# Moving the transposed row-maximum tile to the PSUM bank shared by V and the spread inverse, with the TensorE and ScalarE step orders and waits changed to match

A Trainium2 kernel in raw Bass, reviewed for correctness before it was run.

## The reference

~~~python
import numpy as np
import jax
import jax.numpy as jnp
def _softmax(x, axis=-1):
    return jax.nn.softmax(x, axis=axis)
def _gelu(x):
    return jax.nn.gelu(x, approximate=True)
def _silu(x):
    return jax.nn.silu(x)
def _sigmoid(x):
    return jax.nn.sigmoid(x)
def _layernorm(x, axis=-1, eps=1e-05):
    m = jnp.mean(x, axis=axis, keepdims=True)
    v = jnp.var(x, axis=axis, keepdims=True)
    return (x - m) / jnp.sqrt(v + eps)
def _scatter_add(tgt, idx, src, axis=0):
    return tgt.at[idx].add(src)
def _segment_sum(src, seg, n):
    return jax.ops.segment_sum(src, seg, n)
kernel_name = 'mk_conv_preact_d1_conv_nchw256_r2_e9e849'
def setup_inputs(seed: int=0):
    np.random.seed(seed)
    _w = jnp.asarray
    def _rec_inputs():
        import jax
        import jax.numpy as jnp
        _gk = jax.random.key(seed)
        x = -8.268e-05 + 0.9999 * jax.random.normal(jax.random.fold_in(_gk, 1), (4, 128, 112, 112), jnp.float32)
        return x
    x = _rec_inputs()
    def _L0_conv_setup():
        import jax, jax.numpy as jnp
        import numpy as np
        WS = 7
        HEADS = 8
        SHIFT = WS // 2
        key = jax.random.key(seed)
        k1, k2, k3 = jax.random.split(key, 3)
        B, C, H, W = (4, 128, 112, 112)
        x = jax.random.normal(k1, (B, C, H, W), dtype=jnp.float32)
        w_qkv = jax.random.normal(k2, (3 * C, C), dtype=jnp.float32) * (1.0 / np.sqrt(C))
        b_qkv = jax.random.normal(k3, (3 * C,), dtype=jnp.float32) * 0.02
        return {'x': x, 'w_qkv': w_qkv, 'b_qkv': b_qkv}
    _L0_conv_all = _L0_conv_setup()
    _L0_conv_in = {k: v for k, v in _L0_conv_all.items() if k in ('w_qkv', 'b_qkv')}
    del _L0_conv_all
    return {'x': x, 'L0_conv_w_qkv': _L0_conv_in['w_qkv'], 'L0_conv_b_qkv': _L0_conv_in['b_qkv']}
def reference(x, L0_conv_w_qkv, L0_conv_b_qkv):
    import jax
    import jax.numpy as jnp
    def _L0_conv_ref(x, w_qkv, b_qkv):
        import jax, jax.numpy as jnp
        import numpy as np
        WS = 7
        HEADS = 8
        SHIFT = WS // 2
        B, C, H, W = x.shape
        hd = C // HEADS
        Hn, Wn = (H // WS, W // WS)
        xs = jnp.roll(x, (-SHIFT, -SHIFT), axis=(-2, -1))
        qkv = jnp.einsum('bchw,oc->bohw', xs, w_qkv) + b_qkv[None, :, None, None]
        w = qkv.reshape(B, 3, HEADS, hd, Hn, WS, Wn, WS)
        w = jnp.transpose(w, (1, 0, 4, 6, 2, 5, 7, 3))
        w = w.reshape(3, B, Hn, Wn, HEADS, WS * WS, hd)
        q, k, v = (w[0], w[1], w[2])
        scale = 1.0 / np.sqrt(hd)
        scores = jnp.einsum('bxyhqd,bxyhkd->bxyhqk', q, k) * scale
        attn = jax.nn.softmax(scores, axis=-1)
        out = jnp.einsum('bxyhqk,bxyhkd->bxyhqd', attn, v)
        out = out.reshape(B, Hn, Wn, HEADS, WS, WS, hd)
        out = jnp.transpose(out, (0, 3, 6, 1, 4, 2, 5))
        out = out.reshape(B, C, H, W)
        out = jnp.roll(out, (SHIFT, SHIFT), axis=(-2, -1))
        return out
    def _gn(v, G=32, eps=1e-05):
        B_, C_, H_, W_ = v.shape
        g = v.reshape(B_, G, C_ // G, H_, W_)
        m = jnp.mean(g, axis=(2, 3, 4), keepdims=True)
        s = jnp.var(g, axis=(2, 3, 4), keepdims=True)
        return ((g - m) / jnp.sqrt(s + eps)).reshape(v.shape)
    def _ln_c(v, eps=1e-06):
        m = jnp.mean(v, axis=1, keepdims=True)
        s = jnp.var(v, axis=1, keepdims=True)
        return (v - m) / jnp.sqrt(s + eps)
    def _ln_t(v, eps=1e-05):
        m = jnp.mean(v, axis=-1, keepdims=True)
        s = jnp.var(v, axis=-1, keepdims=True)
        return (v - m) / jnp.sqrt(s + eps)
    def _to_tokens(v):
        B_, C_, H_, W_ = v.shape
        return v.reshape(B_, C_, H_ * W_).transpose(0, 2, 1)
    def _from_tokens(t, like):
        B_, C_, H_, W_ = like.shape
        return t.transpose(0, 2, 1).reshape(B_, C_, H_, W_)
    x = x + _L0_conv_ref(_gn(x), L0_conv_w_qkv, L0_conv_b_qkv)
    return x
_drawn_inputs = setup_inputs
def setup_inputs(seed=0):
    import zlib
    import numpy as np
    out = dict(_drawn_inputs(seed))
    spreads = {}
    factors = {}
    for name, (base, spread) in spreads.items():
        noise = np.random.default_rng([zlib.crc32(name.encode()), seed]).standard_normal(out[name].shape)
        drawn = base * np.exp(spread * noise) if base else spread * noise
        out[name] = jnp.asarray(drawn.astype(out[name].dtype))
    for name, factor in factors.items():
        out[name] = (out[name] * factor).astype(out[name].dtype)
    return out
~~~

## The kernel before

This version passed the check below.

Parts that the change does not touch are left out, as marked.

~~~python
import numpy as np
import concourse.bass as bass
from concourse import mybir
from contextlib import ExitStack
B, C, H, W = 4, 128, 112, 112
WS, SHIFT, HEADS, GN_GROUPS = 7, 3, 8, 32
HD = C // HEADS
PER = C // GN_GROUPS
EPS = 1e-5
TOK = WS * WS
BANDS = H // WS
NW = W // WS
GW = NW // 2
GT = GW * TOK
HP = HEADS // 2
PC = 2 * HD
QP = TOK + 1
ROWS2 = 2 * QP
PITCH = 64
PAIRS = GW // 2
BAND = WS * W
SLOTS = 2 * BANDS
GROUPS = B * BANDS * 2
STAT = 448
CHUNKS = H * W // STAT
Q_LEN = GW * ROWS2
Q_PAD = 128 - ROWS2
PIECES = 7
NEWTON = 3
X_SCALE, W_SCALE = 2.0, 64.0
R_SCALE = 64.0
def window_attention(nc, x, w_qkv, b_qkv, out):
    f32, f16, bf16, i32 = mybir.dt.float32, mybir.dt.float16, mybir.dt.bfloat16, mybir.dt.int32
    ALU, ACT, AX = mybir.AluOpType, mybir.ActivationFunctionType, mybir.AxisListType
# ... lines 35 to 37 left out
    with ctx:
        def sb(name, shape, dt=f32):
            return ctx.enter_context(nc.sbuf_tensor(name, shape, dt))
        def sem(name):
            return ctx.enter_context(nc.semaphore(name))
        image = sb("image", [C, SLOTS * BAND])
        xn = sb("xn", [C, GW, TOK])
        xn_hi, xn_lo = sb("xn_hi", [C, 2, GW, PITCH], f16), sb("xn_lo", [C, 2, GW, PITCH], f16)
        k32 = sb("k32", [C, GT])
        k_hi, k_lo = sb("k_hi", [C, 2, GW, PITCH], f16), sb("k_lo", [C, 2, GW, PITCH], f16)
        q_halves = sb("q_halves", [C, 2, GW, QP], f16)
        q_masks = sb("q_masks", [C, 2, 2 * Q_LEN + Q_PAD], f16)
        neg_max = sb("neg_max", [ROWS2, 2, HP, GW])
        neg_halves = sb("neg_halves", [ROWS2, HP, 32], bf16)
        neg_rows = sb("neg_rows", [C, ROWS2], bf16)
        probs_t = sb("probs_t", [C, HP, PAIRS, ROWS2])
        v_rows = sb("v_rows", [C, 2, PAIRS, C])
        inv32 = sb("inv32", [C, TOK])
        inv_hi, inv_rows = sb("inv_hi", [C, TOK], f16), sb("inv_rows", [C, TOK], f16)
        even_out = sb("even_out", [C, 2, PAIRS, TOK])
        summed = sb("summed", [C, GW, TOK])
        mixed = sb("mixed", [C, 2, GW, TOK])
        stage = sb("stage", [C, 2 * BAND])
        w_nat = sb("w_nat", [C, 3, C])
        w_t = sb("w_t", [C, 3, C])
        w_hi, w_lo = sb("w_hi", [C, 3, C], f16), sb("w_lo", [C, 3, C], f16)
        bias = sb("bias", [C, 3])
        bias_line = sb("bias_line", [PC + 1, C])
        bias_rows = sb("bias_rows", [C, C], f16)
        ones_rows = sb("ones_rows", [C, 2, PITCH], f16)
        ident = sb("ident", [C, C])
        ident16 = sb("ident16", [C, ROWS2], bf16)
        even_odd = sb("even_odd", [C, 2])
        window_of = sb("window_of", [C, GW])
        slot_of = sb("slot_of", [C, GW])
        row_side = sb("row_side", [C, 2])
        same_head = sb("same_head", [C, 2, C])
        own_head = sb("own_head", [C, C])
        pick_window = sb("pick_window", [C, GW, PITCH], bf16)
        pick_head = sb("pick_head", [C, GW, C], f16)
        sum_rows = sb("sum_rows", [C, PAIRS, 2, 2, GW, 2])
        low_rows = sb("low_rows", [C, 1])
        size = sb("size", [C, 3])
        size_b = sb("size_b", [C, 3])
        size_all = sb("size_all", [C, 3])
        fit = sb("fit", [C, 3])
        q_bias, k_bias = sb("q_bias", [C, 1]), sb("k_bias", [C, 1])
        v_scale = sb("v_scale", [C, 2])
        exp_scale = sb("exp_scale", [C, 1])
        stats = sb("stats", [C, CHUNKS, 6])
        mean_blk, var_blk = sb("mean_blk", [C, 32]), sb("var_blk", [C, 32])
        mean_row, var_row = sb("mean_row", [C, 32]), sb("var_row", [C, 32])
        work_a, work_b = sb("work_a", [C, 32]), sb("work_b", [C, 32])
        g_sum, g_var, rs, rs_t = (sb(n, [C, 8]) for n in ("g_sum", "g_var", "rs", "rs_t"))
        half_bits = sb("half_bits", [C, 8], i32)
        agg = sb("agg", [C, 2])
        mean_c, rstd_c = sb("mean_c", [C, 32]), sb("rstd_c", [C, 32])
        shift_c = sb("shift_c", [C, 1])
        psum = ctx.enter_context(nc.psum_tensor("psum", [128, 8, 512], f32))
        ROW_BANKS, COL_BANKS, OUT_BANKS = slice(0, 2), (slice(6, 8), slice(2, 4)), slice(6, 8)
        NEG_BANK, SUM_BANK, QK_BANK, V_BANK, INV_BANK = 0, 3, 4, 5, 5
        PLACE = [w // 2 + PAIRS * (w % 2) for w in range(GW)]
        SPARE_SUM = slice(PAIRS * ROWS2, PAIRS * ROWS2 + TOK)
        SPARE = slice(PAIRS * ROWS2, (PAIRS + 1) * ROWS2)
        loaded0 = [sem(f"loaded_first_{n}") for n in range(PIECES)]
        loaded = [None] + [sem(f"loaded_image_{b}") for b in range(1, B)]
        w_loaded, stored = sem("w_loaded"), sem("stored")
        consts, sized, fitted = sem("consts"), sem("sized"), sem("fitted")
        line_loaded, line_ready = sem("line_loaded"), sem("line_ready")
        ident_made, copies_made, picks_found, picks_made = (sem(n) for n in ("ident_made", "copies_made", "picks_found", "picks_made"))
        w_transposed, w_scaled, w_split, scales_ready = (sem(n) for n in ("w_transposed", "w_scaled", "w_split", "scales_ready"))
        pool_chain, dve_chain, agg_chain = sem("pool_chain"), sem("dve_chain"), sem("agg_chain")
        stats_done, norm_ready = sem("stats_done"), sem("norm_ready")
        waited, waited_sp, waited_pe = sem("waited"), sem("waited_sp"), sem("waited_pe")
        xn_ready, x_high, x_split = sem("xn_ready"), sem("x_high"), sem("x_split")
        k_mm, q_mm, v_mm = sem("k_mm"), sem("q_mm"), sem("v_mm")
        k_evac, k_high, k_split = sem("k_evac"), sem("k_high"), sem("k_split")
        q_high, q_low, q_masked = sem("q_high"), sem("q_low"), sem("q_masked")
        row_mm = [sem("row_mm_0"), sem("row_mm_1")]
        max_done = [sem("max_done_0"), sem("max_done_1")]
        neg_high, neg_split, neg_mm, neg_ready = (sem(n) for n in ("neg_high", "neg_split", "neg_mm", "neg_ready"))
        col_mm = sem("col_mm")
        exp_done = [sem("exp_done_0"), sem("exp_done_1")]
        v_evac, sum_mm, out_mm = sem("v_evac"), sem("sum_mm"), sem("out_mm")
        inv_done, inv_high, inv_split, inv_mm = (sem(n) for n in ("inv_done", "inv_high", "inv_split", "inv_mm"))
        even_done, join_done, mixed_done, add_done = (sem(n) for n in ("even_done", "join_done", "mixed_done", "add_done"))
        def wait(engine, semaphore, count):
            if not isinstance(count, int) or count > 0:
                engine.wait_ge(semaphore, count)
        def in_windows(flat, first, n):
            rows = flat.rearrange("p (r c) -> p r c", c=W)[:, :, first:first + n * WS]
            return rows.rearrange("p r (w c) -> p w r c", c=WS)
        def pieces(half):
            if half == 0:
                return [(0, GW, 0, WS, SHIFT)]
            first = SHIFT + GW * WS
            return [(0, GW - 1, 0, WS, first), (GW - 1, 1, 0, WS - SHIFT, W - (WS - SHIFT)), (GW - 1, 1, WS - SHIFT, SHIFT, 0)]
        def token_view(tokens, piece):
            w0, n, c0, nc_, _ = piece
            return tokens[:, w0:w0 + n, :].rearrange("p w (r c) -> p w r c", c=WS)[:, :, :, c0:c0 + nc_]
        def pixel_view(flat, piece):
            w0, n, c0, nc_, first = piece
            if n > 1:
                return in_windows(flat, first, n)
            rows = flat.rearrange("p (r c) -> p r c", c=W)[:, :, first:first + nc_]
            return rows.rearrange("p r (w c) -> p w r c", c=nc_)
        block = ctx.enter_context(nc.Block())
        @block.sync
        def _(sp):
            sp.dma_start(w_nat[:, :, :], w_qkv.rearrange("(j o) c -> o j c", j=3)).then_inc(w_loaded, 16)
            sp.dma_start(bias[:, :], b_qkv.rearrange("(j o) -> o j", j=3), allow_slow_non_contiguous=True).then_inc(w_loaded, 16)
            def load_rows(b, row, n, semaphore, slot_row):
                sp.dma_start(image[:, slot_row * W:(slot_row + n) * W],
# ... lines 151 to 160 left out
            def store_band(b, y):
                t = b * BANDS + y
                sp.wait_ge(add_done, 2 * t + 2)
                sp.sem_inc(waited_sp, 1)
                at = (y & 1) * BAND
                top = (WS - SHIFT) * W
# ... lines 167 to 178 left out
            def wait_stored(b, y):
                sp.wait_ge(stored, 32 * (b * BANDS + y) + 32)
                sp.sem_inc(waited_sp, 1)
            for b in range(2):
                with sp.Fori(0, BANDS) as y:
# ... lines 184 to 191 left out
        def live(g):
            return not isinstance(g, int) or 0 <= g < GROUPS
        @block.gpsimd
        def _(pool):
# ... lines 196 to 216 left out
            pool.wait_ge(consts, 17)
            for a in range(PAIRS):
                for e in range(2):
                    nc.gpsimd.memset(sum_rows[0:TOK, a, e, :, 2 * a, e], 1.0 / R_SCALE).then_inc(consts, 1)
# ... lines 221 to 223 left out
            pool.wait_ge(consts, 27)
            for a in range(PAIRS):
                for e in range(2):
                    nc.gpsimd.memset(sum_rows[PITCH:PITCH + TOK, a, e, :, 2 * a + 1, e], 1.0 / R_SCALE).then_inc(consts, 1)
# ... lines 228 to 230 left out
            def split_x(g, par):
                pool.wait_ge(xn_ready, g + 1)
                wait(pool, v_mm, g - 1)
                pool.sem_inc(waited, 1)
                nc.gpsimd.tensor_scalar(xn_hi[:, par, :, 0:TOK], xn[:, :, :], 1.0, 0.0, ALU.mult, ALU.add).then_inc(x_high, 1)
                pool.wait_ge(x_high, g + 1)
                nc.gpsimd.tensor_tensor(xn_lo[:, par, :, 0:TOK], xn[:, :, :], xn_hi[:, par, :, 0:TOK],
                                        ALU.subtract).then_inc(x_split, 1)
            def split_k(g, par):
                pool.wait_ge(k_evac, g + 1)
                wait(pool, col_mm, g - 1)
                pool.sem_inc(waited, 1)
                k = k32[:, :].rearrange("p (w k) -> p w k", k=TOK)
                nc.gpsimd.tensor_scalar(k_hi[:, par, :, 0:TOK], k, 1.0, 0.0, ALU.mult, ALU.add).then_inc(k_high, 1)
                pool.wait_ge(k_high, g + 1)
                nc.gpsimd.tensor_tensor(k_lo[:, par, :, 0:TOK], k, k_hi[:, par, :, 0:TOK], ALU.subtract).then_inc(k_split, 1)
            def split_max(g, par):
                pool.wait_ge(max_done[0], g + 1)
                pool.wait_ge(max_done[1], g + 1)
                wait(pool, neg_mm, g)
                pool.sem_inc(waited, 1)
                nc.gpsimd.tensor_scalar(neg_halves[:, :, 0:GW], neg_max[:, par, :, :], 1.0, 0.0, ALU.mult,
                                        ALU.add).then_inc(neg_high, 1)
# ... lines 254 to 256 left out
            def add_image(g, t, half):
                pool.wait_ge(mixed_done, g + 2)
                if half == 0:
                    wait(pool, stored, 32 * (t - 1))
                pool.sem_inc(waited, 1)
                at, st = (t & (SLOTS - 1)) * BAND, (t & 1) * BAND
                for piece in pieces(half):
# ... lines 264 to 273 left out
                    add_image(g - 3, n - 2 + par, 1 - par)
                if live(g + 2):
                    split_x(g + 2, par)
            for g in range(-2, 4):
                step(g, g // 2, g & 1)
            with pool.Fori(2, GROUPS // 2 - 1) as n:
                step(2 * n, n, 0)
                step(2 * n + 1, n, 1)
            for g in range(GROUPS - 2, GROUPS + 3):
                step(g, g // 2, g & 1)
        @block.scalar
        def _(act):
            act.wait_ge(ident_made, 1)
            nc.scalar.copy(ident16[:, :], ident[:, 0:ROWS2]).then_inc(copies_made, 1)
            act.wait_ge(picks_found, 1)
            nc.scalar.copy(pick_window[:, :, 0:TOK], window_of[:, :, None].broadcast_to([C, GW, TOK])).then_inc(picks_made, 1)
            act.wait_ge(fitted, 1)
            act.wait_ge(w_transposed, 1)
            for w in (w_hi, w_t):
                for n in range(3):
                    nc.scalar.activation(w[:, n, :], psum[:, QK_BANK, n * C:(n + 1) * C], ACT.Identity,
                                         scale=fit[:, n:n + 1]).then_inc(w_scaled, 1)
            act.wait_ge(picks_found, 2)
            for w in range(GW):
                nc.scalar.activation(pick_head[:, w, :], own_head[:, :], ACT.Identity,
                                     scale=slot_of[:, w:w + 1]).then_inc(picks_made, 1)
            def normalise(g, t, half):
                wait(act, x_split, g)
                at = (t & (SLOTS - 1)) * BAND
                for piece in pieces(half):
                    last = nc.scalar.activation(token_view(xn, piece), pixel_view(image[:, bass.ds(at, BAND)], piece),
                                                ACT.Identity, bias=shift_c[:, 0:1], scale=rstd_c[:, 0:1])
                last.then_inc(xn_ready, 1)
            def evac_k(g):
                act.wait_ge(k_mm, g + 1)
                wait(act, k_split, g)
                nc.scalar.activation(k32[:, :], psum[:, QK_BANK, 0:GT], ACT.Identity, bias=k_bias[:, 0:1]).then_inc(k_evac, 1)
            def evac_q(g):
                act.wait_ge(q_mm, g + 1)
                wait(act, q_masked, g)
                nc.scalar.activation(q_halves[:, 0, :, 0:TOK], psum[:, QK_BANK, 0:GT].rearrange("p (w q) -> p w q", q=TOK),
                                     ACT.Identity, bias=q_bias[:, 0:1]).then_inc(q_high, 1)
            def evac_neg(g):
                act.wait_ge(neg_mm, g + 1)
                wait(act, col_mm, g)
                nc.scalar.copy(neg_rows[:, :], psum[:, NEG_BANK, SPARE]).then_inc(neg_ready, 1)
            def exp(g, u):
                act.wait_ge(col_mm, g + 1)
                wait(act, out_mm, g)
                nc.scalar.activation(probs_t[:, 2 * u:2 * u + 2, :, :].rearrange("p h a q -> p h (a q)"),
                                     psum[:, COL_BANKS[u], 0:PAIRS * ROWS2], ACT.Exp, scale=exp_scale[:, 0:1]).then_inc(exp_done[u], 1)
            def evac_v(g, par):
                act.wait_ge(v_mm, g + 1)
                wait(act, out_mm, g - 1)
                nc.scalar.copy(v_rows[:, par, :, :].rearrange("p a d -> p (a d)"), psum[:, V_BANK, :]).then_inc(v_evac, 1)
            def high_inverse(g):
                act.wait_ge(inv_done, g + 1)
                wait(act, inv_split, g)
                nc.scalar.copy(inv_hi[:, :], inv32[:, :]).then_inc(inv_high, 1)
            def evac_even(g):
                act.wait_ge(out_mm, g + 1)
                wait(act, join_done, g + 1)
                even = psum[:, OUT_BANKS, :].rearrange("p s (a q) -> p s a q", a=PAIRS)[:, :, :, 0:TOK]
                nc.scalar.activation(even_out[:, :, :, :], even, ACT.Identity, scale=v_scale[:, 0:1]).then_inc(even_done, 1)
            def step(g, n, par):
                if live(g):
                    evac_k(g)
                if live(g + 2):
                    normalise(g + 2, n + 1, par)
                if live(g - 2):
                    high_inverse(g - 2)
                if live(g - 1):
                    evac_neg(g - 1)
                if live(g - 2):
                    evac_even(g - 2)
                if live(g):
                    evac_v(g, par)
                if live(g + 1):
                    evac_q(g + 1)
                if live(g - 1):
                    exp(g - 1, 0)
                    exp(g - 1, 1)
            act.wait_ge(norm_ready, 1)
            step(-2, -1, 0)
            act.wait_ge(scales_ready, 1)
            for g in range(-1, 4):
                step(g, g // 2, g & 1)
            with act.Fori(2, BANDS - 1) as n:
                step(2 * n, n, 0)
                step(2 * n + 1, n, 1)
            for b in range(1, B):
                act.wait_ge(norm_ready, b + 1)
                with act.Fori(b * BANDS - 1, (b + 1) * BANDS - 1) as n:
                    step(2 * n, n, 0)
                    step(2 * n + 1, n, 1)
            for g in range(GROUPS - 2, GROUPS + 2):
                step(g, g // 2, g & 1)
        @block.vector
        def _(dve):
            chained = [0]
            def chain(instruction):
                chained[0] += 1
                instruction.then_inc(dve_chain, 1)
                dve.wait_ge(dve_chain, chained[0])
            dve.sem_inc(join_done, 1)
            dve.sem_inc(mixed_done, 1)
            chain(nc.vector.memset(mean_blk[:, :], 0.0))
            chain(nc.vector.memset(var_blk[:, :], 0.0))
            chain(nc.vector.memset(xn_hi[:, :, :, TOK:PITCH], 0.0))
            chain(nc.vector.memset(xn_lo[:, :, :, TOK:PITCH], 0.0))
            chain(nc.vector.memset(pick_window[:, :, TOK:PITCH], 0.0))
            dve.wait_ge(w_loaded, 32)
            chain(nc.vector.tensor_reduce(size[:, :], w_nat[:, :, :], AX.X, ALU.add, apply_absolute_value=True))
            chain(nc.vector.tensor_reduce(size_b[:, :], bias[:, :].rearrange("p (j o) -> p j o", o=1), AX.X, ALU.add,
                                          apply_absolute_value=True))
            nc.vector.tensor_tensor(size[:, :], size[:, :], size_b[:, :], ALU.add).then_inc(sized, 1)
            dve.wait_ge(ident_made, 1)
            chain(nc.vector.tensor_reduce(even_odd[:, :], ident[:, :].rearrange("p (h e d) -> p e h d", e=2, d=HD), AX.XY, ALU.add))
            chain(nc.vector.tensor_reduce(window_of[:, :], ident[:, :].rearrange("p (h t w) -> p t w h", t=4, w=GW)[:, 0], AX.X,
                                          ALU.add))
            chain(nc.vector.tensor_reduce(work_b[:, 0:GW], ident[:, :].rearrange("p (h t w) -> p t w h", t=4, w=GW)[:, 1], AX.X,
                                          ALU.add))
            nc.vector.tensor_tensor(window_of[:, :], window_of[:, :], work_b[:, 0:GW], ALU.add).then_inc(picks_found, 1)
            slots = ident[:, :].rearrange("p (c t w e) -> p t w c e", c=HP, t=2, e=2)
# ... lines 398 to 411 left out
            def work_out_scales():
# ... lines 413 to 421 left out
                dve.wait_ge(consts, 35)
                for row in (slice(0, 1), slice(PC, PC + 1)):
                    chain(nc.vector.tensor_scalar(bias_line[row, :], bias_line[row, :], fit[row, 2:3], X_SCALE, ALU.mult, ALU.mult))
                    last = nc.vector.tensor_copy(bias_rows[row, :], bias_line[row, :])
                chain(last)
                row = slice(PC, PC + 1)
                nc.vector.tensor_tensor(bias_rows[row, :], bias_line[row, :], bias_rows[row, :], ALU.subtract).then_inc(line_ready, 1)
            def take_stats(at, chunk):
# ... lines 430 to 467 left out
            def offer(b):
                wait(dve, xn_ready, b * 2 * BANDS)
                scatter_groups()
                nc.vector.scalar_tensor_tensor(shift_c[:, :], mean_c[:, 0:1], -1.0, rstd_c[:, 0:1], ALU.mult,
                                               ALU.mult).then_inc(norm_ready, 1)
            def low_q(g):
                dve.wait_ge(q_high, g + 1)
                nc.vector.scalar_tensor_tensor(q_halves[:, 1, :, 0:TOK], psum[:, QK_BANK, 0:GT].rearrange("p (w q) -> p w q", q=TOK),
                                               q_bias[:, 0:1], q_halves[:, 0, :, 0:TOK], ALU.add, ALU.subtract).then_inc(q_low, 1)
            def mask_q(g, par):
                dve.wait_ge(q_low, g + 1)
                wait(dve, col_mm, g - 1)
                both = q_masks[:, par, 0:2 * Q_LEN].rearrange("p (n e q) -> p n e q", e=2, q=QP)
                for e in range(2):
# ... lines 482 to 484 left out
            def maximum(g, par, j):
                dve.wait_ge(row_mm[j], g + 1)
                wait(dve, neg_split, g - 1)
                nc.vector.tensor_reduce(neg_max[:, par, 2 * j:2 * j + 2, :], psum[0:ROWS2, ROW_BANKS, 0:GT]
                                        .rearrange("p h (w k) -> p h w k", k=TOK), AX.X, ALU.max, negate=True).then_inc(max_done[j], 1)
            def invert(g):
                dve.wait_ge(sum_mm, g + 1)
                nc.vector.reciprocal(inv32[:, :], psum[:, SUM_BANK, SPARE_SUM]).then_inc(inv_done, 1)
            def low_inverse(g):
                dve.wait_ge(inv_high, g + 1)
                wait(dve, inv_mm, g)
                nc.vector.scalar_tensor_tensor(inv_rows[:, :], inv_hi[:, :], low_rows[:, 0:1], inv32[:, :],
                                               ALU.mult, ALU.add).then_inc(inv_split, 1)
            def join(g):
                dve.wait_ge(even_done, g + 1)
                wait(dve, mixed_done, g + 1)
                odd = psum[:, OUT_BANKS, :].rearrange("p s (a q) -> p (s a) q", a=PAIRS)[:, :, QP:QP + TOK]
                last = nc.vector.scalar_tensor_tensor(summed[:, :, :], odd, v_scale[:, 1:2], even_out[:, :, :, :].rearrange("p s a q -> p (s a) q"),
                                                      ALU.mult, ALU.add)
                last.then_inc(join_done, 1)
            def scale_rows(g, par):
                dve.wait_ge(inv_mm, g + 1)
                dve.wait_ge(join_done, g + 2)
                wait(dve, add_done, g - 1)
                nc.vector.tensor_tensor(mixed[:, par, :, :].rearrange("p (a s) q -> p s a q", s=2),
                                        psum[:, INV_BANK, 0:GT].rearrange("p (s a q) -> p s a q", s=2, q=TOK),
                                        summed[:, :, :].rearrange("p (s a) q -> p s a q", s=2), ALU.mult).then_inc(mixed_done, 1)
            def step(g, n, par, chunks=(), image_at=None, first=None, before=None, after=None):
                if first:
# ... lines 514 to 535 left out
            def two_steps(n, chunk=None, image_at=None):
                step(2 * n, n, 0, () if chunk is None else (chunk,), image_at)
                step(2 * n + 1, n, 1, () if chunk is None else (chunk + 1,), image_at)
            def change_image(b):
                n = b * BANDS - 3
# ... lines 541 to 544 left out
            for n in range(PIECES):
                if n == PIECES // 2:
                    pick_heads()
                if n == PIECES - 2:
                    fit_weights()
                dve.wait_ge(loaded0[n], 16 if n < PIECES - 1 else 32)
                for chunk in range(n * CHUNKS // PIECES, (n + 1) * CHUNKS // PIECES):
                    take_stats(chunk * STAT, chunk)
# ... lines 553 to 566 left out
            for b in (1, 2):
                change_image(b)
                at = ((b + 1) % 2) * BANDS * BAND
                first = b * BANDS - 1
                for n in range(4):
                    dve.wait_ge(loaded[b + 1], 32 * -(-(2 * n + 2) * STAT // BAND))
                    two_steps(first + n, 2 * n, at)
                dve.wait_ge(loaded[b + 1], 32 * BANDS)
                with dve.Fori(4, CHUNKS // 2) as n:
                    two_steps(n + first, 2 * n, at)
            change_image(B - 1)
            with dve.Fori((B - 1) * BANDS - 1, GROUPS // 2 - 1) as n:
                two_steps(n)
            for g in range(GROUPS - 2, GROUPS + 2):
                step(g, g // 2, g & 1)
        @block.tensor
        def _(pe):
            pe.wait_ge(w_loaded, 32)
            pe.wait_ge(ident_made, 1)
            for j in range(3):
                last = nc.tensor.transpose(psum[:, QK_BANK, j * C:(j + 1) * C], w_nat[:, j, :], ident[:, :])
            last.then_inc(w_transposed, 1)
            pe.wait_ge(w_scaled, 6)
            pe.wait_ge(w_split, 1)
            pe.wait_ge(consts, 35)
            pe.wait_ge(copies_made, 1)
            pe.wait_ge(picks_made, GW + 1)
            products = ((w_hi, xn_hi), (w_hi, xn_lo), (w_lo, xn_hi))
            def project_k(g, par):
                pe.wait_ge(q_low, g + 1)
                for n, (w, xs) in enumerate(products):
                    last = nc.tensor.matmul(psum[:, QK_BANK, 0:GT], w[:, 1, :], xs[:, par, :, 0:TOK], start=n == 0, stop=n == 2)
                last.then_inc(k_mm, 1)
            def project_q(g, par):
                pe.wait_ge(x_split, g + 1)
                wait(pe, k_evac, g)
                for n, (w, xs) in enumerate(products):
                    last = nc.tensor.matmul(psum[:, QK_BANK, 0:GT], w[:, 0, :], xs[:, par, :, 0:TOK], start=n == 0, stop=n == 2)
                last.then_inc(q_mm, 1)
            def project_v(g, par):
                if isinstance(g, int) and g == 0:
                    pe.wait_ge(line_ready, 1)
                wait(pe, v_evac, g)
                wait(pe, mixed_done, g - 1)
                nc.tensor.matmul(psum[:, V_BANK, :].rearrange("p (a d) -> p a d", a=PAIRS), ones_rows[:, :, :].rearrange("p s k -> p (s k)"),
                                 bias_rows[:, None, :].broadcast_to([C, PAIRS, C]), start=True, stop=False, skip_group_check=True)
                for a in range(PAIRS):
                    for n, (wv, xs) in enumerate(products):
                        last = nc.tensor.matmul(psum[:, V_BANK, a * C:(a + 1) * C],
                                                xs[:, par, 2 * a:2 * a + 2, :].rearrange("p w k -> p (w k)"),
                                                wv[:, 2, :], start=False, stop=n == 2, skip_group_check=True)
                last.then_inc(v_mm, 1)
            def row_scores(g, par, j):
                if j == 0:
                    pe.wait_ge(q_masked, g + 1)
                    pe.wait_ge(k_split, g + 1)
                    wait(pe, neg_ready, g)
                wait(pe, max_done[1 - j], g + j)
                for w in range(GW):
                    for n, (low, k) in enumerate(((0, k_hi), (0, k_lo), (Q_LEN, k_hi))):
                        for h in (2 * j, 2 * j + 1):
                            rows = slice(h * PC, (h + 1) * PC)
                            last = nc.tensor.matmul(psum[:, ROW_BANKS.start + h - 2 * j, w * TOK:(w + 1) * TOK],
                                                    q_masks[rows, par, low + w * ROWS2:low + w * ROWS2 + 128], k[rows, par, w, 0:TOK],
                                                    start=n == 0, stop=n == 2, skip_group_check=True)
                last.then_inc(row_mm[j], 1)
            def turn_max(g):
                pe.wait_ge(neg_split, g + 1)
                nc.tensor.matmul(psum[:, NEG_BANK, SPARE], neg_halves[:, :, :].rearrange("p h r -> p (h r)"), ident16[0:ROWS2, :],
                                 start=True, stop=True, skip_group_check=True).then_inc(neg_mm, 1)
            def column_scores(g, par):
                wait(pe, exp_done[1], g)
                wait(pe, inv_done, g)
                wait(pe, join_done, g + 1)
                for a in range(PAIRS):
                    for n, (k, low) in enumerate(((k_hi, 0), (k_lo, 0), (k_hi, Q_LEN))):
                        for s in range(2):
                            w, side = 2 * a + s, slice(PITCH * s, PITCH * (s + 1))
                            for h in range(HP):
                                rows = slice(h * PC, (h + 1) * PC)
                                nc.tensor.matmul(psum[side, COL_BANKS[h // 2].start + h % 2, a * ROWS2:(a + 1) * ROWS2], k[rows, par, w, :],
                                                 q_masks[rows, par, low + w * ROWS2:low + (w + 1) * ROWS2],
                                                 start=a == 0 and n == 0, stop=False, skip_group_check=True)
                pe.wait_ge(neg_ready, g + 1)
                for a in range(PAIRS):
                    for h in range(HP):
                        rows = slice(h * PC, (h + 1) * PC)
                        last = nc.tensor.matmul(psum[:, COL_BANKS[h // 2].start + h % 2, a * ROWS2:(a + 1) * ROWS2],
                                                pick_window[rows, 2 * a:2 * a + 2, :].rearrange("p w k -> p (w k)"),
                                                neg_rows[rows, :], start=False, stop=True, skip_group_check=True)
                last.then_inc(col_mm, 1)
            def sum_keys(g):
                pe.wait_ge(exp_done[0], g + 1)
                pe.wait_ge(exp_done[1], g + 1)
                for a in range(PAIRS):
                    for e in range(2):
                        for c in range(HP):
                            last = nc.tensor.matmul(psum[c * PC:(c + 1) * PC, SUM_BANK, SPARE_SUM],
                                                    sum_rows[:, a, e, :, :, :].rearrange("p t w s -> p (t w s)"),
                                                    probs_t[:, c, a, e * QP:e * QP + TOK],
                                                    start=a + e == 0, stop=a + e == PAIRS, skip_group_check=True)
                last.then_inc(sum_mm, 1)
            def weigh(g, par):
                pe.wait_ge(v_evac, g + 1)
                wait(pe, join_done, g + 1)
                pe.sem_inc(waited_pe, 1)
                for a in range(PAIRS):
                    for c in range(HP):
                        for s in range(2):
                            side = slice(PITCH * s, PITCH * (s + 1))
                            last = nc.tensor.matmul(psum[c * PC:(c + 1) * PC, OUT_BANKS.start + s, a * C:a * C + ROWS2],
                                                    v_rows[side, par, a, c * PC:(c + 1) * PC], probs_t[side, c, a, :],
                                                    start=True, stop=True, skip_group_check=True)
                last.then_inc(out_mm, 1)
            def spread_inverse(g, after_v=True):
                pe.wait_ge(inv_split, g + 1)
                if after_v:
                    pe.wait_ge(v_evac, g + 3)
                else:
                    pe.wait_ge(mixed_done, g + 1)
                for w in range(GW):
                    last = nc.tensor.matmul(psum[:, INV_BANK, PLACE[w] * TOK:(PLACE[w] + 1) * TOK], pick_head[:, w, :], inv_rows[:, :],
                                            start=True, stop=True, skip_group_check=True)
                last.then_inc(inv_mm, 1)
            def step(g, par):
                if live(g):
                    project_v(g, par)
                if live(g - 2):
                    sum_keys(g - 2)
                if live(g - 1):
                    turn_max(g - 1)
                if live(g - 2):
                    weigh(g - 2, par)
                if live(g + 1):
                    project_q(g + 1, 1 - par)
                if live(g):
                    row_scores(g, par, 0)
                if live(g - 2):
                    spread_inverse(g - 2, live(g))
                if live(g - 1):
                    column_scores(g - 1, 1 - par)
                if live(g):
                    row_scores(g, par, 1)
                if live(g + 1):
                    project_k(g + 1, 1 - par)
            for g in range(-1, 2):
                step(g, g & 1)
            with pe.Fori(1, GROUPS // 2 - 1) as n:
                step(2 * n, 0)
                step(2 * n + 1, 1)
            for g in range(GROUPS - 2, GROUPS + 2):
                step(g, g & 1)
_INS = ["x", "L0_conv_w_qkv", "L0_conv_b_qkv"]
_OUT = (B, C, H, W)
def kernel(**inputs):
    import numpy as _np
    import concourse.bacc as _bacc
    from concourse.bass_utils import run_bass_kernel_spmd as _run
    nc = _bacc.Bacc("TRN2", target_bir_lowering=False, num_devices=1)
    arrays, args = {}, []
    for name in _INS:
        a = _np.ascontiguousarray(inputs[name])
        arrays[f"in_{name}_dram"] = a
        args.append(nc.dram_tensor(f"in_{name}_dram", a.shape, mybir.dt.from_np(a.dtype), kind="ExternalInput").ap())
    args.append(nc.dram_tensor("out_dram", _OUT, mybir.dt.float32, kind="ExternalOutput").ap())
    window_attention(nc, *args)
    r = _run(nc, [arrays], core_ids=[0])
    return r.results[0]["out_dram"]
~~~

## The change

The transposed negative row maxima leave bank 0, where they forced `row_scores(g, par, 0)` to wait for `neg_ready`, and go to the free columns 392 to 491 of bank 5. TensorE can then run the first half of the row scores without waiting for the ScalarE evacuation of the previous group's maxima. `turn_max` now follows `row_scores(g, par, 0)` and sits just before `spread_inverse`, so both fill bank 5 after V has been evacuated. `evac_neg` moves to just before the exponentials, and new waits keep its read apart from the TensorE writes to that bank.

~~~diff
--- before.py
+++ after.py
@@ -94,12 +94,12 @@
         mean_c, rstd_c = sb("mean_c", [C, 32]), sb("rstd_c", [C, 32])
         shift_c = sb("shift_c", [C, 1])
         psum = ctx.enter_context(nc.psum_tensor("psum", [128, 8, 512], f32))
         ROW_BANKS, COL_BANKS, OUT_BANKS = slice(0, 2), (slice(6, 8), slice(2, 4)), slice(6, 8)
-        NEG_BANK, SUM_BANK, QK_BANK, V_BANK, INV_BANK = 0, 3, 4, 5, 5
+        NEG_BANK, SUM_BANK, QK_BANK, V_BANK, INV_BANK = 5, 3, 4, 5, 5
         PLACE = [w // 2 + PAIRS * (w % 2) for w in range(GW)]
         SPARE_SUM = slice(PAIRS * ROWS2, PAIRS * ROWS2 + TOK)
-        SPARE = slice(PAIRS * ROWS2, (PAIRS + 1) * ROWS2)
+        SPARE = slice(GT, GT + ROWS2)
         loaded0 = [sem(f"loaded_first_{n}") for n in range(PIECES)]
         loaded = [None] + [sem(f"loaded_image_{b}") for b in range(1, B)]
         w_loaded, stored = sem("w_loaded"), sem("stored")
         consts, sized, fitted = sem("consts"), sem("sized"), sem("fitted")
@@ -314,8 +314,9 @@
                 nc.scalar.activation(q_halves[:, 0, :, 0:TOK], psum[:, QK_BANK, 0:GT].rearrange("p (w q) -> p w q", q=TOK),
                                      ACT.Identity, bias=q_bias[:, 0:1]).then_inc(q_high, 1)
             def evac_neg(g):
                 act.wait_ge(neg_mm, g + 1)
+                wait(act, inv_mm, g)
                 wait(act, col_mm, g)
                 nc.scalar.copy(neg_rows[:, :], psum[:, NEG_BANK, SPARE]).then_inc(neg_ready, 1)
             def exp(g, u):
                 act.wait_ge(col_mm, g + 1)
@@ -341,16 +342,16 @@
                 if live(g + 2):
                     normalise(g + 2, n + 1, par)
                 if live(g - 2):
                     high_inverse(g - 2)
-                if live(g - 1):
-                    evac_neg(g - 1)
                 if live(g - 2):
                     evac_even(g - 2)
                 if live(g):
                     evac_v(g, par)
                 if live(g + 1):
                     evac_q(g + 1)
+                if live(g - 1):
+                    evac_neg(g - 1)
                 if live(g - 1):
                     exp(g - 1, 0)
                     exp(g - 1, 1)
             act.wait_ge(norm_ready, 1)
@@ -607,8 +608,9 @@
                 if isinstance(g, int) and g == 0:
                     pe.wait_ge(line_ready, 1)
                 wait(pe, v_evac, g)
                 wait(pe, mixed_done, g - 1)
+                wait(pe, neg_ready, g - 1)
                 nc.tensor.matmul(psum[:, V_BANK, :].rearrange("p (a d) -> p a d", a=PAIRS), ones_rows[:, :, :].rearrange("p s k -> p (s k)"),
                                  bias_rows[:, None, :].broadcast_to([C, PAIRS, C]), start=True, stop=False, skip_group_check=True)
                 for a in range(PAIRS):
                     for n, (wv, xs) in enumerate(products):
@@ -619,9 +621,8 @@
             def row_scores(g, par, j):
                 if j == 0:
                     pe.wait_ge(q_masked, g + 1)
                     pe.wait_ge(k_split, g + 1)
-                    wait(pe, neg_ready, g)
                 wait(pe, max_done[1 - j], g + j)
                 for w in range(GW):
                     for n, (low, k) in enumerate(((0, k_hi), (0, k_lo), (Q_LEN, k_hi))):
                         for h in (2 * j, 2 * j + 1):
@@ -629,10 +630,15 @@
                             last = nc.tensor.matmul(psum[:, ROW_BANKS.start + h - 2 * j, w * TOK:(w + 1) * TOK],
                                                     q_masks[rows, par, low + w * ROWS2:low + w * ROWS2 + 128], k[rows, par, w, 0:TOK],
                                                     start=n == 0, stop=n == 2, skip_group_check=True)
                 last.then_inc(row_mm[j], 1)
-            def turn_max(g):
+            def turn_max(g, after_v=True):
+                if after_v:
+                    pe.wait_ge(v_evac, g + 2)
+                else:
+                    pe.wait_ge(mixed_done, g)
                 pe.wait_ge(neg_split, g + 1)
+                pe.sem_inc(waited_pe, 1)
                 nc.tensor.matmul(psum[:, NEG_BANK, SPARE], neg_halves[:, :, :].rearrange("p h r -> p (h r)"), ident16[0:ROWS2, :],
                                  start=True, stop=True, skip_group_check=True).then_inc(neg_mm, 1)
             def column_scores(g, par):
                 wait(pe, exp_done[1], g)
@@ -677,13 +683,12 @@
                             last = nc.tensor.matmul(psum[c * PC:(c + 1) * PC, OUT_BANKS.start + s, a * C:a * C + ROWS2],
                                                     v_rows[side, par, a, c * PC:(c + 1) * PC], probs_t[side, c, a, :],
                                                     start=True, stop=True, skip_group_check=True)
                 last.then_inc(out_mm, 1)
-            def spread_inverse(g, after_v=True):
+            def spread_inverse(g):
                 pe.wait_ge(inv_split, g + 1)
-                if after_v:
-                    pe.wait_ge(v_evac, g + 3)
-                else:
+                if isinstance(g, int) and g == GROUPS - 1:
+                    pe.wait_ge(neg_ready, g + 1)
                     pe.wait_ge(mixed_done, g + 1)
                 for w in range(GW):
                     last = nc.tensor.matmul(psum[:, INV_BANK, PLACE[w] * TOK:(PLACE[w] + 1) * TOK], pick_head[:, w, :], inv_rows[:, :],
                                             start=True, stop=True, skip_group_check=True)
@@ -692,18 +697,18 @@
                 if live(g):
                     project_v(g, par)
                 if live(g - 2):
                     sum_keys(g - 2)
-                if live(g - 1):
-                    turn_max(g - 1)
                 if live(g - 2):
                     weigh(g - 2, par)
                 if live(g + 1):
                     project_q(g + 1, 1 - par)
                 if live(g):
                     row_scores(g, par, 0)
+                if live(g - 1):
+                    turn_max(g - 1, live(g))
                 if live(g - 2):
-                    spread_inverse(g - 2, live(g))
+                    spread_inverse(g - 2)
                 if live(g - 1):
                     column_scores(g - 1, 1 - par)
                 if live(g):
                     row_scores(g, par, 1)
~~~

## The check

The check is the build for the chip, then a run in the instruction-level simulator with its race detector on. The run must end, and the outputs must be finite and agree with the reference within bounds. The ways it can end:

A. it passes
B. a data race: two accesses to the same memory (SBUF, PSUM or DRAM) that nothing orders, a PSUM bank conflict among them
C. a semaphore race: a wait that different increments can meet, or an increment or clear that is not ordered with a wait and can change what the wait sees
D. deadlock or hang: instructions wait on each other for ever, whether the build finds the cycle, the simulator stops, or the run times out
E. NaN or inf turns up in an output or on the way
F. wrong values: finite, but they differ from the reference by more than the check allows
G. a read of memory that was never written or still holds another tile's data, or an access out of bounds
H. the build refuses the kernel: no space, an operand or instruction that the hardware rules do not allow, or a check of the builder such as low-precision accumulation
I. the chip stops the program with an error

## The review, before the run

**Geometry.** `GT` is 392 and `ROWS2` is 100, so `SPARE` is columns 392–491 of bank 5, inside 512. `spread_inverse` writes 0–391 and V writes all 512. No bytes of NEG and INV overlap, but all three share one bank over 128 partitions. Each `start=True` in `turn_max` and `spread_inverse` is a single-matmul group. A later start clears written-bits and leaves data alone, as already happens among the eight `spread_inverse` matmuls. V's accumulation is finished before either starts.

**TensorE writes against readers, bank 5.** In step g:
- `project_v(g)` waits `v_evac` g, `mixed_done` g-1 (`scale_rows(g-3)`, given the initial increment) and `neg_ready` g-1 (`evac_neg(g-2)`). Safe.
- `turn_max(g-1)` waits `v_evac` g+1, so `evac_v(g)` has finished. `spread_inverse(g-2)` follows in program order. Safe.
- `evac_neg(g-1)` waits `neg_mm` g and `inv_mm` g-1, so both matmul sets are complete before ScalarE reads. Safe.
- Tail, with GROUPS = 128: `turn_max(127)` waits `mixed_done` 127, which is `scale_rows(125)`. `spread_inverse(127)` waits `neg_ready` 128 and `mixed_done` 128. Safe.

**ScalarE read against VectorE read, bank 5.** This is the place that deserves the least trust.
- `evac_neg(g-1)` reads columns 392–491 on all partitions once `inv_mm` reaches g-1.
- `scale_rows(g-2)` reads `psum[:, INV_BANK, 0:GT]` on all partitions once `inv_mm` reaches g-1 and `join_done` reaches g.
- The same `spread_inverse(g-2)` releases both. `scale_rows` does not wait on `neg_ready`, and `evac_neg` does not wait on `mixed_done`.
- In the steady state the VectorE order, which is not shown, might order them by chance. `mask_q(g+1)` and `maximum(g, par, 1)` both depend on `column_scores(g-1)`, and so on `neg_ready` g.
- In step 128 that help is gone, because groups 128 and 129 are not live. `scale_rows(126)` then waits only on `inv_mm` 127, `join_done` 128 and `add_done` 125. `evac_neg(127)` waits on `neg_mm` 128, `inv_mm` 127 and `col_mm` 127. `join(126)` needs `evac_even(126)`, which ScalarE issues before `evac_neg(127)`, so nothing orders the two reads. They can start together.
- The Trainium skill's "PSUM — Partial Sum Buffer" says ScalarE and VectorE reading one bank and quadrant at once collide, even at disjoint columns.
- Before the change the NEG read was in bank 0. It followed `max_done`, and it preceded the next row scores through `neg_ready`, so no such pair existed there. Bank 5 was also strictly serial: V, `evac_v`, inverse, `scale_rows`.

**Deadlock.**
- ScalarE blocks at `evac_neg(g-1)` only on `turn_max(g-1)`, `spread_inverse(g-2)` and the earlier `column_scores(g-2)`.
- Their needs include `evac_v(g)`, `high_inverse(g-2)`, `evac_k(g)`, `mask_q(g)`, `split_k(g)` and `maximum(g-1, ·, 1)`. The ScalarE ones are issued earlier in the same step, and the others do not need `neg_ready` g.
- `exp(g-1)` already had all of these needs through `column_scores`, so no new cycle appears.
- `split_max(g)` waits `neg_mm` g, which `row_mm[1]` of group g already implies.

**Counts.** `neg_mm`, `inv_mm`, `neg_ready` and `v_evac` each get one increment per group from one engine, with no clears. First trips with counts of zero or less are skipped by `wait`. The TensorE loop starts at g = 2 and waits `neg_ready` 1, which can be met. `waited_pe` is never waited on.

**Buffers.**
- `neg_rows` is still protected by `col_mm` g, and `neg_halves` by `neg_mm` g.
- `v_rows`, `q_halves` and `even_out` keep their own waits, so moving `evac_neg` behind their evacuations is harmless.
- Dropping `neg_ready` from `row_scores` is correct, because bank 0 no longer holds NEG and `max_done[1]` still guards it.

**Numerics.** The same products are formed and evacuated, and no dtype changes. NEG is written by `turn_max` before every read.

The doubt left is whether the detector counts two unordered reads of one PSUM bank by different engines. The hardware rule says they conflict, and the wait pattern covers only TensorE against each reader.

Chances: A 40%, B 49%, C 2%, D 4%, E 1%, F 1%, G 1%, H 1%, I 1%.

Forecast: B

## The result

The version failed with a data race.

~~~text
PsumBankConflict: PSUM bank conflict (core 0): DVE READ(psum) and the earlier Activation READ(psum) both use PSUM bank 5, partitions 0-31, and nothing orders them: the earlier instruction is Activation instruction #41 and engine DVE is only synchronized with Activation instructions through #40. Two engines may not access one 2048-byte PSUM bank within the same 32-partition quadrant at the same time, reads included and whether or not their bytes overlap (here partitions 0-127 on Activation and 0-127 on DVE): the bank is one single-ported RAM per partition and the hardware does not arbitrate. On trn2 the NEFF runs to completion and NRT reports TRAINIUM_NC_ERROR_TYPE_PSUM_COLLISION (NRT_EXEC_COMPLETED_WITH_ERR, code 1004), a colliding read can return corrupted data and a colliding Activation or DVE write is mostly dropped; measured for every pairing of a PE write, an Activation read or write and a DVE read or write in one block, clean across quadrants and across banks. Order the two with a semaphore wait, or put them on different banks. (neuron-cc's scheduler fences such pairs, in a pass concourse does not run; Tile serializes the accesses to each PSUM bank.)
Prior Instruction I-694 : ACT TensorCopy wait:S[col_mm]>=1 out=[dt.bfloat16@neg_rows_set:[[100, 128], [1, 100]]] in=[dt.float32@psum_set+2952:[[4096, 128], [1, 100]]]  update:S[neg_ready]++1
Current Instruction I-1406 : DVE TensorTensor wait:S[join_done]>=2 out=[dt.float32@mixed_set:[[784, 128], [49, 2], [98, 4], [1, 49]]] in=[dt.float32@psum_set+2560:[[4096, 128], [1, 392]], dt.float32@summed_set:[[392, 128], [1, 392]]] op=AluOpType.mult  update:S[mixed_done]++1
Prior Instruction Traceback:
  File 
~~~

## The repair

A later version passed the same check. Against the failing version:

~~~diff
--- before.py
+++ after.py
@@ -499,18 +499,19 @@
             def join(g):
                 dve.wait_ge(even_done, g + 1)
                 wait(dve, mixed_done, g + 1)
                 odd = psum[:, OUT_BANKS, :].rearrange("p s (a q) -> p (s a) q", a=PAIRS)[:, :, QP:QP + TOK]
                 last = nc.vector.scalar_tensor_tensor(summed[:, :, :], odd, v_scale[:, 1:2], even_out[:, :, :, :].rearrange("p s a q -> p (s a) q"),
                                                       ALU.mult, ALU.add)
                 last.then_inc(join_done, 1)
             def scale_rows(g, par):
                 dve.wait_ge(inv_mm, g + 1)
+                dve.wait_ge(neg_ready, min(g + 2, GROUPS) if isinstance(g, int) else g + 2)
                 dve.wait_ge(join_done, g + 2)
                 wait(dve, add_done, g - 1)
                 nc.vector.tensor_tensor(mixed[:, par, :, :].rearrange("p (a s) q -> p s a q", s=2),
                                         psum[:, INV_BANK, 0:GT].rearrange("p (s a q) -> p s a q", s=2, q=TOK),
                                         summed[:, :, :].rearrange("p (s a) q -> p s a q", s=2), ALU.mult).then_inc(mixed_done, 1)
             def step(g, n, par, chunks=(), image_at=None, first=None, before=None, after=None):
                 if first:
                     first()
                 if live(g):
~~~

## Why

**The two reads.** The tool names an ACT TensorCopy that updates `neg_ready` with `wait:S[col_mm]>=1`, and a DVE TensorTensor that updates `mixed_done` with `wait:S[join_done]>=2`.
- `evac_neg(g)` waits `wait(act, col_mm, g)`, so 1 means `evac_neg(1)`.
- `scale_rows(g)` waits `dve.wait_ge(join_done, g + 2)`, so 2 means `scale_rows(0)`.
- Bank 5 starts at element 2560. The DVE read starts at 2560, column 0. The ACT read starts at 2952, which is 2560 + 392, column `GT`. The bytes are disjoint, but both reads cover partitions 0-127 of one bank.

**The cause.** `NEG_BANK` goes from 0 to 5 and `SPARE` becomes `slice(GT, GT + ROWS2)`. A ScalarE read thereby lands in the bank that VectorE reads in `scale_rows`. The change adds waits that keep TensorE apart from each reader (`neg_ready` in `project_v`, `v_evac` or `mixed_done` in `turn_max`, `inv_mm` in `evac_neg`). It adds none between the two readers.

**The order of events.** In TensorE step 2, `turn_max(1)` brings `neg_mm` to 2, then `spread_inverse(0)` brings `inv_mm` to 1. `evac_neg(1)` waits `neg_mm` 2, `inv_mm` 1 and `col_mm` 1. `scale_rows(0)` waits `inv_mm` 1 and `join_done` 2; its `add_done` count is negative and skipped. The same `inv_mm` increment is therefore needed by both, and neither waits for the other. `join(0)` needs `evac_even(0)`, but ScalarE issues that before `evac_neg(1)`, so it gives no order.

**The tool's numbers.** Counting the printed `nc.scalar` calls from 1:

| Part | Calls | Total |
|---|---|---|
| setup | 16 | 16 |
| step -2 | 1 | 17 |
| step -1 | 4 | 21 |
| step 0 | 4 | 25 |
| step 1 | 9 | 34 |

Step 2 runs `evac_k(2)` 35, `normalise(4)` 36, `high_inverse(0)` 37, `evac_even(0)` 38, `evac_v(2)` 39, `evac_q(3)` 40 and `evac_neg(1)` 41. So #41 is the reading copy. #40 is `evac_q(3)`, whose `q_high` is waited on by `low_q(3)`. The message thus fits a VectorE queue with `low_q(3)` before `scale_rows(0)`, and with nothing before it that depends on `neg_ready` 2.

**The repair.** One line does it: `dve.wait_ge(neg_ready, min(g + 2, GROUPS) if isinstance(g, int) else g + 2)`. `neg_ready` reaches g + 2 when `evac_neg(g+1)` completes, so `scale_rows(g)` starts only after that read. The `min` is needed only for g = 127: `neg_ready` ends at 128, and a wait for 129 would never be met.

This is a cure: it is a real completion wait between the two instructions. The neighbouring pairs were already ordered:
- `evac_neg(g+2)` waits `inv_mm` g+2. That matmul set follows `project_v(g+3)`, which waits `mixed_done` g+2, that is `scale_rows(g)`.
- At the tail, `turn_max(127)` waits for `scale_rows(125)`, and `spread_inverse(127)` waits `neg_ready` 128.

The repair changes nothing else. The `waited_pe` increment has no part in the fault. The moved ScalarE order has: in the old order `evac_neg(g-1)` stood ahead of `evac_even(g-2)`, so `even_done` and `join_done` would have put its read before `scale_rows(g-2)`. That order could not stay as it was, because `turn_max(g-1)` now waits for `evac_v(g)`, which the old order issues after `evac_neg(g-1)`.

**Not settled.** The run stopped at this pair. Whether later pairs, such as `evac_neg(127)` with `scale_rows(126)`, would also be reported in the failing version is not run. What the added wait costs in overlap is not shown.

## On a chip

It can do harm on a chip: the Trainium skill's "PSUM — Partial Sum Buffer" reports that a ScalarE read and a VectorE read of one bank and quadrant that overlap in time raise `PSUM_COLLISION` (status 1004) and mostly return wrong data, at disjoint columns too. Whether these two reads would in fact overlap in time on a chip is not shown.

## The review in hindsight

The review named the right fault and the right pair. The deciding step was to list the waits on both sides of bank 5 and see that "The same `spread_inverse(g-2)` releases both", with no `neg_ready` wait in `scale_rows` and no `mixed_done` wait in `evac_neg`. It then applied the bank rule to two reads at disjoint columns.

The reported pair comes much earlier than the case on which its proof rested. It wrote that in the steady state the VectorE order "might order them by chance", through `mask_q(g+1)` or `maximum(g, par, 1)`, and rested the proof on step 128. The tool reports the first pair that exists, `evac_neg(1)` with `scale_rows(0)`, in step 2. There VectorE was synchronized only through `evac_q(3)`, so neither of those instructions stood in front of `scale_rows(0)`. The VectorE step body is left out above, so this could not be read from the printed code, and the caution was fair.

The deadlock, count and buffer findings agree with the repaired version passing on one added wait.

## What to carry to other kernels

When a tile moves into a PSUM bank that already has users, list every engine that touches the bank and check each pair, readers against readers included. Disjoint columns do not separate two engines in one bank and quadrant. Two consumers on different engines released by the same producer semaphore get no order from it, so if both use one bank and quadrant, then unless another chain of completion waits orders them, one needs a wait on the other's completion, or a different bank. When an engine's steps are reordered, check which such chains the old order carried. When such a wait is added, compare its count on the last trip with the final value of the semaphore.
